# Reordering the final feed-forward-only iteration: the routing-weight transpose, the gates and the down products on PE and DVE

A Trainium2 kernel in raw Bass, reviewed for correctness before it was run.

## The reference

~~~python
import numpy as np
import jax
import jax.numpy as jnp
def _softmax(x, axis=-1):
    return jax.nn.softmax(x, axis=axis)
def _gelu(x):
    return jax.nn.gelu(x, approximate=True)
def _silu(x):
    return jax.nn.silu(x)
def _sigmoid(x):
    return jax.nn.sigmoid(x)
def _layernorm(x, axis=-1, eps=1e-05):
    m = jnp.mean(x, axis=axis, keepdims=True)
    v = jnp.var(x, axis=axis, keepdims=True)
    return (x - m) / jnp.sqrt(v + eps)
def _scatter_add(tgt, idx, src, axis=0):
    return tgt.at[idx].add(src)
def _segment_sum(src, seg, n):
    return jax.ops.segment_sum(src, seg, n)
kernel_name = 'mk_decoder_preln_d1_seqx_r4_0e5453'
def setup_inputs(seed: int=0):
    np.random.seed(seed)
    _w = jnp.asarray
    def _rec_inputs():
        import jax
        import jax.numpy as jnp
        _rk = jax.random.key(seed)
        x = 7.22e-05 + 1 * jax.random.normal(jax.random.fold_in(_rk, 1), (8, 512, 256), jnp.float32)
        _lenS = 512 - jax.random.randint(jax.random.fold_in(_rk, 7), (8,), 0, max(1, 512 // 4) + 1, jnp.int32)
        _lenS2 = 512 - jax.random.randint(jax.random.fold_in(_rk, 8), (8,), 0, max(1, 512 // 4) + 1, jnp.int32)
        _ctx_1024P = jax.random.normal(jax.random.fold_in(_rk, 11), (8, 16, 256), jnp.float32)
        _ctx_1024c = jax.random.dirichlet(jax.random.fold_in(_rk, 511), 0.3 * jnp.ones((16,), jnp.float32), (8, 512))
        _ctx_1024t = jnp.einsum('bsk,bkd->bsd', _ctx_1024c, _ctx_1024P)
        _ctx_1024t = _ctx_1024t * jax.lax.rsqrt(jnp.mean(jnp.square(_ctx_1024t)) + 1e-12) * 0.953939
        ctx_1024 = 4.13588e-05 + 0.999923 * (_ctx_1024t + 0.3 * jax.random.normal(jax.random.fold_in(_rk, 611), (8, 512, 256), jnp.float32))
        return (x, ctx_1024)
    x, ctx_1024 = _rec_inputs()
    def _L0_attn_setup():
        import jax, jax.numpy as jnp
        import numpy as np
        EMBED_DIM = 256
        NUM_HEADS = 16
        HEAD_DIM = EMBED_DIM // NUM_HEADS
        SCALING = HEAD_DIM ** (-0.5)
        key = jax.random.key(seed)
        k1, k2, k3, k4, k5 = jax.random.split(key, 5)
        B, S, E, H = (2, 512, EMBED_DIM, NUM_HEADS)
        x = jax.random.normal(k1, (B, S, E), dtype=jnp.float32)
        W_A = jax.random.normal(k2, (H, E), dtype=jnp.float32) * E ** (-0.5)
        W_V = jax.random.normal(k3, (E, E), dtype=jnp.float32) * E ** (-0.5)
        W_O = jax.random.normal(k4, (E, E), dtype=jnp.float32) * E ** (-0.5)
        b_O = jax.random.normal(k5, (E,), dtype=jnp.float32) * 0.01
        return {'x': x, 'W_A': W_A, 'W_V': W_V, 'W_O': W_O, 'b_O': b_O}
    _L0_attn_all = _L0_attn_setup()
    _L0_attn_in = {k: v for k, v in _L0_attn_all.items() if k in ('W_A', 'W_V', 'W_O', 'b_O')}
    del _L0_attn_all
    def _L0_xattn_setup():
        import jax, jax.numpy as jnp
        import numpy as np
        B, S, D_IN, D_OUT = (4, 512, 256, 256)
        USE_MASK = True
        key = jax.random.key(seed)
        ks = jax.random.split(key, 6)
        return {'inputs_for_keys': jax.random.normal(ks[0], (B, S, D_IN), jnp.float32), 'inputs_for_values': jax.random.normal(ks[1], (B, S, D_IN), jnp.float32), 'inputs_for_queries': jax.random.normal(ks[2], (B, S, D_IN), jnp.float32), 'WK': jax.random.normal(ks[3], (D_IN, D_OUT), jnp.float32) * 0.1, 'WV': jax.random.normal(ks[4], (D_IN, D_OUT), jnp.float32) * 0.1, 'WQ': jax.random.normal(ks[5], (D_IN, D_OUT), jnp.float32) * 0.1}
    _L0_xattn_all = _L0_xattn_setup()
    _L0_xattn_in = {k: v for k, v in _L0_xattn_all.items() if k in ('WK', 'WV', 'WQ')}
    del _L0_xattn_all
    def _L0_ffn_setup():
        import jax, jax.numpy as jnp
        import numpy as np
        HIDDEN = 256
        N_ROUTED = 16
        N_SHARED = 2
        TOP_K = 2
        MID_R = HIDDEN // 4
        MID_S = HIDDEN // 2
        key = jax.random.key(seed)
        ks = jax.random.split(key, 8)
        s = 0.02
        return {'x': jax.random.normal(ks[0], (2, 256, HIDDEN), dtype=jnp.float32), 'router_w': jax.random.normal(ks[1], (HIDDEN, N_ROUTED), dtype=jnp.float32) * s, 'wg_r': jax.random.normal(ks[2], (N_ROUTED, HIDDEN, MID_R), dtype=jnp.float32) * s, 'wu_r': jax.random.normal(ks[3], (N_ROUTED, HIDDEN, MID_R), dtype=jnp.float32) * s, 'wd_r': jax.random.normal(ks[4], (N_ROUTED, MID_R, HIDDEN), dtype=jnp.float32) * s, 'wg_s': jax.random.normal(ks[5], (N_SHARED, HIDDEN, MID_S), dtype=jnp.float32) * s, 'wu_s': jax.random.normal(ks[6], (N_SHARED, HIDDEN, MID_S), dtype=jnp.float32) * s, 'wd_s': jax.random.normal(ks[7], (N_SHARED, MID_S, HIDDEN), dtype=jnp.float32) * s}
    _L0_ffn_all = _L0_ffn_setup()
    _L0_ffn_in = {k: v for k, v in _L0_ffn_all.items() if k in ('router_w', 'wg_r', 'wu_r', 'wd_r', 'wg_s', 'wu_s', 'wd_s')}
    del _L0_ffn_all
    return {'x': x, 'ctx_1024': ctx_1024, 'L0_attn_W_A': _L0_attn_in['W_A'], 'L0_attn_W_V': _L0_attn_in['W_V'], 'L0_attn_W_O': _L0_attn_in['W_O'], 'L0_attn_b_O': _L0_attn_in['b_O'], 'L0_xattn_WK': _L0_xattn_in['WK'], 'L0_xattn_WV': _L0_xattn_in['WV'], 'L0_xattn_WQ': _L0_xattn_in['WQ'], 'L0_ffn_router_w': _L0_ffn_in['router_w'], 'L0_ffn_wg_r': _L0_ffn_in['wg_r'], 'L0_ffn_wu_r': _L0_ffn_in['wu_r'], 'L0_ffn_wd_r': _L0_ffn_in['wd_r'], 'L0_ffn_wg_s': _L0_ffn_in['wg_s'], 'L0_ffn_wu_s': _L0_ffn_in['wu_s'], 'L0_ffn_wd_s': _L0_ffn_in['wd_s']}
def reference(x, ctx_1024, L0_attn_W_A, L0_attn_W_V, L0_attn_W_O, L0_attn_b_O, L0_xattn_WK, L0_xattn_WV, L0_xattn_WQ, L0_ffn_router_w, L0_ffn_wg_r, L0_ffn_wu_r, L0_ffn_wd_r, L0_ffn_wg_s, L0_ffn_wu_s, L0_ffn_wd_s):
    import jax
    import jax.numpy as jnp
    def _L0_attn_ref(x, W_A, W_V, W_O, b_O):
        import jax, jax.numpy as jnp
        import numpy as np
        EMBED_DIM = 256
        NUM_HEADS = 16
        HEAD_DIM = EMBED_DIM // NUM_HEADS
        SCALING = HEAD_DIM ** (-0.5)
        B, S, E = x.shape
        H, D = (NUM_HEADS, HEAD_DIM)
        z = jnp.einsum('bse,he->bsh', x, W_A) * SCALING
        z = jax.nn.softmax(z, axis=1)
        zp = jnp.transpose(z, (0, 2, 1))
        i = jnp.arange(S)[:, None]
        j = jnp.arange(S)[None, :]
        idx = (i - j) % S
        tril = (j <= i).astype(x.dtype)
        roll = zp[:, :, idx] * tril
        v = jnp.einsum('bse,fe->bsf', x, W_V).reshape(B, S, H, D)
        out = jnp.einsum('bhij,bjhd->bihd', roll, v).reshape(B, S, E)
        return jnp.einsum('bse,fe->bsf', out, W_O) + b_O
    def _L0_xattn_ref(inputs_for_keys, inputs_for_values, inputs_for_queries, WK, WV, WQ):
        import jax, jax.numpy as jnp
        import numpy as np
        B, S, D_IN, D_OUT = (4, 512, 256, 256)
        USE_MASK = True
        K = jnp.einsum('bsd,de->bse', inputs_for_keys, WK)
        V = jnp.einsum('bsd,de->bse', inputs_for_values, WV)
        Q = jnp.einsum('bsd,de->bse', inputs_for_queries, WQ)
        dk = jnp.asarray(K.shape[2], jnp.float32)
        score = jnp.einsum('bqd,bkd->bqk', Q, K) / jnp.sqrt(dk)
        if USE_MASK:
            q_idx = jnp.arange(S)[:, None]
            k_idx = jnp.arange(S)[None, :]
            mask = jnp.where(k_idx > q_idx, -jnp.inf, 0.0).astype(score.dtype)
            score = score + mask[None, :, :]
        soft_score = jax.nn.softmax(score, axis=-1)
        return jnp.einsum('bqk,bkd->bqd', soft_score, V)
    def _L0_ffn_ref(x, router_w, wg_r, wu_r, wd_r, wg_s, wu_s, wd_s):
        import jax, jax.numpy as jnp
        import numpy as np
        HIDDEN = 256
        N_ROUTED = 16
        N_SHARED = 2
        TOP_K = 2
        MID_R = HIDDEN // 4
        MID_S = HIDDEN // 2
        orig_shape = x.shape
        flat = x.reshape(-1, orig_shape[-1])
        gs = jnp.einsum('td,ndm->tnm', flat, wg_s)
        us = jnp.einsum('td,ndm->tnm', flat, wu_s)
        out = jnp.einsum('tnm,nmd->td', jax.nn.silu(gs) * us, wd_s)
        logits = (flat @ router_w).astype(jnp.float32)
        probs = jax.nn.softmax(logits, axis=-1)
        weights, indices = jax.lax.top_k(probs, TOP_K)
        weights = weights / (weights.sum(axis=-1, keepdims=True) + 1e-09)
        weights = weights.astype(x.dtype)
        comb = jnp.sum(jax.nn.one_hot(indices, N_ROUTED, dtype=x.dtype) * weights[..., None], axis=1)
        g = jnp.einsum('td,edm->tem', flat, wg_r)
        u = jnp.einsum('td,edm->tem', flat, wu_r)
        h = jax.nn.silu(g) * u
        h = h * comb[:, :, None]
        out = out + jnp.einsum('tem,emd->td', h, wd_r)
        return out.reshape(orig_shape)
    x = x + _L0_attn_ref(_layernorm(x, axis=-1), L0_attn_W_A, L0_attn_W_V, L0_attn_W_O, L0_attn_b_O)
    x = x + _L0_xattn_ref(_layernorm(x, axis=-1), ctx_1024, ctx_1024, L0_xattn_WK, L0_xattn_WV, L0_xattn_WQ)
    x = x + _L0_ffn_ref(_layernorm(x, axis=-1), L0_ffn_router_w, L0_ffn_wg_r, L0_ffn_wu_r, L0_ffn_wd_r, L0_ffn_wg_s, L0_ffn_wu_s, L0_ffn_wd_s)
    return x
_drawn_inputs = setup_inputs
def setup_inputs(seed=0):
    import zlib
    import numpy as np
    out = dict(_drawn_inputs(seed))
    spreads = {}
    factors = {'L0_attn_b_O': 8.0,
     'L0_ffn_router_w': 8.0,
     'L0_ffn_wg_r': 8.0,
     'L0_ffn_wu_r': 8.0,
     'L0_ffn_wd_r': 8.0,
     'L0_ffn_wg_s': 4.813,
     'L0_ffn_wu_s': 4.722,
     'L0_ffn_wd_s': 4.782}
    for name, (base, spread) in spreads.items():
        noise = np.random.default_rng([zlib.crc32(name.encode()), seed]).standard_normal(out[name].shape)
        drawn = base * np.exp(spread * noise) if base else spread * noise
        out[name] = jnp.asarray(drawn.astype(out[name].dtype))
    for name, factor in factors.items():
        out[name] = (out[name] * factor).astype(out[name].dtype)
    return out
~~~

## The kernel before

This version passed the check below.

Parts that the change does not touch are left out, as marked.

~~~python
from contextlib import ExitStack
import concourse.bass as bass
from concourse import mybir
P = 128
ALU = mybir.AluOpType
ACT = mybir.ActivationFunctionType
AX = mybir.AxisListType
F32 = mybir.dt.float32
F16 = mybir.dt.float16
BF16 = mybir.dt.bfloat16
U32 = mybir.dt.uint32
I32 = mybir.dt.int32
B, S, E = 8, 512, 256
H, D = 16, 16
NE, MR = 16, 64
C = S // P
K2 = E // P
NSH = 2
PAIRS = NE * MR // P
MID = NSH + PAIRS
PAD = P
ZROW = PAD + S
EPS = 1e-5
NEG = -1e30
SLOTS = 3
X_H = 256.0
X_W = 64.0
X_Z = 4096.0
X_V = 16.0
X_MIX = 64.0
X_QK = 1024.0
X_Q = 256.0
X_VX = 16.0
X_P = 4096.0
X_MID = 16.0
TURNED = ["mix.0", "mix.1", "combT", "h2.0", "h2.1", "pt0", "pt1", "pt2", "pt3", "h3.0", "h3.1", "h1.0", "h1.1", "none"]
SCORE = ["z", "g0", "g1", "g2", "s0", "s1", "g3", "s2", "g4", "s3", "g5", "g6", "g7", "g8", "g9", "none"]
ROWS = (["logit", "v0", "v2", "u0", "o0", "o2", "u1", "u2", "u3", "u4", "p0", "u5", "p1", "u6", "p2", "u7"]
        + ["p3", "u8", "u9", "none"])
AHEAD = 3
CONTEXT_AT = {4: (3, (0, 1)), 5: (3, (2, 3)), 6: (4, (0, 1)), 7: (4, (2, 3)), 8: (5, (0, 1, 2, 3))}
SAME_PAIR = {5: 2, 6: 4, 7: 6}
CONTEXT_IN = {2: 6, 3: 7}
UNITS = 4
# ... lines 45 to 49 left out
class Banks:
# ... lines 51 to 66 left out
    def reach(self, eng, signal, it, use=None):
        key = (id(eng), signal is self.ready)
        at = self.reached.get(key, 0)
        to = len(self.order) if use is None else self.order.index(use)
        if to > at:
            eng.wait_ge(signal.sem, signal.at(it, at))
            eng.sem_inc(signal.sem, to - at)
        self.reached[key] = 0 if use is None else to + 1
    def fill(self, pe, it, use):
        self.reach(pe, self.ready, it, use)
# ... lines 77 to 86 left out
def decoder_layer(nc, x, ctxT, wa, wv, wo, bo, wq, wk, wvx, rw, gu_s, wd_s, gu_r, wd_r, out):
    with ExitStack() as ctx:
        def sb(name, shape, dt=F32):
            return ctx.enter_context(nc.sbuf_tensor(name, shape, dt))
        def bank(name, shape=(P, 512), dt=F32):
            return ctx.enter_context(nc.psum_tensor(name, list(shape), dt))
        def sem(name):
            return ctx.enter_context(nc.semaphore(name))
# ... lines 95 to 106 left out
        NS, NR = 2 * NSH * P, 2 * PAIRS * P
# ... lines 108 to 184 left out
        EARLY, MIDDLE = names.index("wk") + 1, names.index("rw")
# ... lines 186 to 192 left out
        for name, _, _, k, n in loads:
            if name in borrowed:
                buffer, c = borrowed[name]
                flat = buffer[:, c:c + k * n // E].rearrange("p c e -> p (c e)")
            else:
                flat = stage[:, at:at + k * n]
                at += k * n
# ... lines 200 to 215 left out
        comb_dram = nc.dram_tensor("comb_scratch", [NE, S], F32, kind="Internal").ap()
        q_dram = nc.dram_tensor("q_scratch", [B, P, 2 * K2 * S], F16, kind="Internal").ap()
        v_dram = nc.dram_tensor("v_scratch", [B, P, 2 * C * E], F16, kind="Internal").ap()
        z_dram = nc.dram_tensor("z_scratch", [B, 2 * H, ZROW], F16, kind="Internal").ap()
# ... lines 220 to 277 left out
        y_ready = sig("y_ready", 1)
        y_taken = sig("y_taken", 1, 2)
        def hold(eng, signal, value):
            eng.wait_ge(signal.sem, value)
# ... lines 282 to 304 left out
        def _(sp):
# ... lines 306 to 309 left out
            def load_context(n):
                if n >= 2:
                    sp.wait_ge(c_split.sem, c_split.at(n - 2 if n < B - 1 else n - 1, K2))
                sp.dma_start(cT_ins[n], ctxT[n].rearrange("(k p) s -> p k s", p=P)).then_inc(c_loaded[n], 16)
            def store_context(n):
# ... lines 315 to 336 left out
            def iteration(it, f, m, d, n, c=None):
# ... lines 338 to 382 left out
                if d:
                    sp.wait_ge(y_taken.sem, y_taken.at(it - 2, 1))
                    sp.dma_start(out[it - 2].rearrange("(c p) e -> p c e", p=P), x_out[:]).then_inc(y_stored.sem, 16)
            iteration(0, True, False, False, True)
# ... lines 387 to 391 left out
        def _(pool):
# ... lines 393 to 428 left out
            def iteration(it, f, m, d, n, c=None):
# ... lines 430 to 460 left out
                for j in range(MID):
# ... lines 462 to 465 left out
                    if first and j in (0, 2):
                        part_context_columns(4 + j // 2)
                    if n and j == (4 if d else 5 if m else 1):
                        reciprocal_deviation(it + 1, 0)
                    if m and j == (8 if first else 6):
                        reciprocal_deviation(it - 1, 2)
            reciprocal_deviation(0, 0)
            iterations(pool, iteration, 0)
        @block.scalar
        def _(act):
# ... lines 476 to 488 left out
            def part_turned(it, b, dst, hi, use, scale=1.0, reverse=False):
                for k in range(K2):
                    act.wait_ge(turned.ready.sem, turned.is_ready(it, f"{use}.{k}"))
                    src = turned.bank(f"{use}.{k}")[:]
                    act.activation(dst[:, 0, k], backwards(src) if reverse else src, ACT.Copy,
                                   scale=scale).then_inc(hi.sem, 1)
            def take_mix(b, g):
# ... lines 496 to 534 left out
            def iteration(it, f, m, d, n, c=None):
# ... lines 536 to 569 left out
                if c is not None:
                    part_context_columns(c)
                for j in range(AHEAD):
                    if c is not None and j == 1:
                        part_context(c, range(UNITS))
# ... lines 575 to 581 left out
                if m:
                    part_turned(it, it - 1, h2T, h2T_hi, "h2")
                    exp_scores(it, it - 1, 0)
                    exp_scores(it, it - 1, 1)
                for j in range(AHEAD, MID):
                    if d:
                        part_mid(it - 2, j - 1)
                        tanh(it, it - 2, j)
                    if m and j < C + AHEAD:
                        part_prob(it, it - 1, j - AHEAD)
                        if j - 1 < C:
                            exp_scores(it, it - 1, j - 1)
                    if first and j == AHEAD:
                        part_context_columns(4)
                    if first and j in CONTEXT_AT:
# ... lines 597 to 614 left out
        def _(dve):
# ... lines 616 to 618 left out
            for n in range(3):
                dve.sem_inc(h_ready[n].sem, 1)
            dve.sem_inc(y_taken.sem, 2)
            def part_weights(some):
                for i in some:
# ... lines 624 to 651 left out
            def part_turned(it, b, dst, hi, use, reverse=False):
                for k in range(K2):
                    turned.take(dve, it, f"{use}.{k}")
                    dve.wait_ge(hi.sem, hi.at(b, k + 1))
                    src = turned.bank(f"{use}.{k}")[:]
                    dve.tensor_tensor(dst[:, 1, k], backwards(src) if reverse else src, dst[:, 0, k],
                                      ALU.subtract).then_inc(turned.taken.sem, 1)
            def part_values(it, b, c):
# ... lines 660 to 695 left out
                dve.scalar_tensor_tensor(x_res[:, c], rows.bank(f"p{c}")[:, 0:E], s_rsum[:, c:c + 1], x_res[:, c],
                                         ALU.mult, ALU.add).then_inc(rows.taken.sem, 1)
            def gate(it, b, j):
                to = gated[:, j % SLOTS]
                score.take(dve, it, f"g{j}")
                rows.take(dve, it, f"u{j}")
                dve.wait_ge(tanh_done.sem, tanh_done.at(b, j + 1))
                dve.scalar_tensor_tensor(to, to, 1.0, score.bank(f"g{j}")[:], ALU.add,
                                         ALU.mult).then_inc(score.taken.sem, 1)
                dve.wait_ge(score.taken.sem, score.is_taken(it, f"g{j}"))
                if j >= NSH:
                    loaded = comb_loaded[2 * (j - NSH) // PAIRS]
                    dve.wait_ge(loaded.sem, loaded.at(b, 32))
                    dve.tensor_tensor(to, to, comb_rows[:, j - NSH], ALU.mult).then_inc(opened.sem, 1)
                    dve.wait_ge(opened.sem, opened.at(b, j - NSH + 1))
                dve.wait_ge(rows.ready.sem, rows.is_ready(it, f"u{j}"))
                dve.scalar_tensor_tensor(to, to, X_MID / (2 * (X_H * X_W) ** 2), rows.bank(f"u{j}")[:], ALU.mult,
                                         ALU.mult).then_inc(rows.taken.sem, 1)
                dve.wait_ge(rows.taken.sem, rows.is_taken(it, f"u{j}"))
                dve.sem_inc(gated_done.sem, 1)
            def route(it, b):
                rows.take(dve, it, "logit")
                dve.wait_ge(rows.ready.sem, rows.is_ready(it, "logit"))
                dve.tensor_scalar(logit[:], rows.bank("logit")[:, 0:C * NE].rearrange("p (c e) -> p c e", c=C),
                                  1 / (X_H * X_W), None, ALU.mult).then_inc(rows.taken.sem, 1)
                hold(dve, rows.taken, rows.is_taken(it, "logit"))
                for c in range(C):
                    last = dve.max(top[:, c], logit[:, c])
                last.then_inc(topped.sem, 1)
                hold(dve, topped, topped.at(b, 1))
                for c in range(C):
                    last = dve.max_index(top_i[:, c], top[:, c], logit[:, c])
                last.then_inc(top_found.sem, 1)
                dve.tensor_tensor(e2_in[:], top[:, :, 1], top[:, :, 0], ALU.subtract).then_inc(shifted.sem, 1)
                dve.tensor_tensor(l_shift[:], logit[:], top[:, :, 0:1].to_broadcast([P, C, NE]),
                                  ALU.subtract).then_inc(shifted.sem, 1)
                dve.wait_ge(top_found.sem, top_found.at(b, 1))
                dve.tensor_copy(top_f[:], top_i[:, :, 0:2]).then_inc(weighed.sem, 1)
            def weigh(b):
                dve.wait_ge(l_exped.sem, l_exped.at(b, 2))
                dve.reduce_sum(l_sum[:], l_exp[:], AX.X).then_inc(weighed.sem, 1)
                dve.tensor_scalar(w_one[:], e2[:], 1.0, None, ALU.add).then_inc(weighed.sem, 1)
                dve.wait_ge(weighed.sem, weighed.at(b, 3))
                dve.scalar_tensor_tensor(w_den[:], l_sum[:], 1e-9, w_one[:], ALU.mult, ALU.add).then_inc(weighed.sem, 1)
                dve.wait_ge(weighed.sem, weighed.at(b, 4))
                dve.reciprocal(w_1[:], w_den[:]).then_inc(weighed.sem, 1)
                dve.wait_ge(weighed.sem, weighed.at(b, 5))
                dve.tensor_tensor(w_2[:], w_1[:], e2[:], ALU.mult).then_inc(weighed.sem, 1)
                dve.wait_ge(weighed.sem, weighed.at(b, 6))
                for c in range(C):
                    dve.tensor_scalar(comb1[:, c], expert_no[:], top_f[:, c, 0:1], w_1[:, c:c + 1],
                                      ALU.is_equal, ALU.mult)
                    last = dve.tensor_scalar(comb2[:, c], expert_no[:], top_f[:, c, 1:2], w_2[:, c:c + 1],
                                             ALU.is_equal, ALU.mult)
                last.then_inc(weighed.sem, 1)
                dve.wait_ge(weighed.sem, weighed.at(b, 7))
                dve.tensor_tensor(comb[:], comb1[:], comb2[:], ALU.add).then_inc(weighed.sem, 1)
            def take_comb(it):
                turned.take(dve, it, "combT")
                dve.wait_ge(turned.ready.sem, turned.is_ready(it, "combT"))
                dve.tensor_copy(combT[:], turned.bank("combT")[0:NE, :]).then_inc(turned.taken.sem, 1)
            def x_statistics(b):
                dve.wait_ge(x_loaded.sem, x_loaded.at(b, 16))
                aggregate(b, 0, statistics(0, x_in, range(C)))
            def iteration(it, f, m, d, n, c=None):
                first = f and m and not d
                if first:
                    part_context(1, (0, 1))
                    part_weights(range(10, 12))
                    part_context(1, (2, 3))
                    part_weights(range(12, len(pieces)))
                if f:
                    score.take(dve, it, "z")
                    dve.wait_ge(score.ready.sem, score.is_ready(it, "z"))
                    dve.reduce_max(z_nmax[:], score.bank("z")[0:H, :], AX.X, negate=True).then_inc(z_maxed.sem, 1)
                    dve.wait_ge(z_maxed.sem, z_maxed.at(it, 1))
                    dve.tensor_scalar(z_bias[:], z_nmax[:], D ** -0.5 / (X_H * X_W), None,
                                      ALU.mult).then_inc(z_maxed.sem, 1)
                if d:
                    route(it, it - 2)
                    if not m:
                        score.take(dve, it, "g0")
                        rows.take(dve, it, "u0")
                if f:
                    dve.wait_ge(z_exped.sem, z_exped.at(it, 1))
                    dve.reciprocal(z_rsum[:], z_sum[:]).then_inc(score.taken.sem, 1)
                if d:
                    weigh(it - 2)
                if f:
                    part_values(it, it, 0)
                if m:
                    part_turned(it, it - 1, mixT, mixT_hi, "mix")
                if f:
                    part_values(it, it, 2)
                if f and not m:
                    part_context(0, (0, 1))
                    x_statistics(1)
                    part_context(0, (2, 3))
                    normalise(1, 0, 0, x_in, h1)
                    part_weights(range(MIDDLE, 10))
                if d and m:
                    take_comb(it)
                if d:
                    gate(it, it - 2, 0)
                if m:
                    dve.wait_ge(x_biased.sem, x_biased.at(it - 1, 1))
                    dve.wait_ge(x_kept.sem, x_kept.at(it - 2, 1))
                    for k in range(0, C, 2):
                        rows.take(dve, it, f"o{k}")
                        dve.wait_ge(rows.ready.sem, rows.is_ready(it, f"o{k}"))
                        dve.scalar_tensor_tensor(x_res[:, k:k + 2],
                                                 rows.bank(f"o{k}")[:].rearrange("p (c e) -> p c e", c=2),
                                                 1 / (X_MIX * X_W), x_bo[:, k:k + 2], ALU.mult,
                                                 ALU.add).then_inc(rows.taken.sem, 1)
                        hold(dve, rows.taken, rows.is_taken(it, f"o{k}"))
                        last = statistics(1, x_res, range(k, k + 2))
                    aggregate(it - 1, 1, last)
                if d and not m:
                    take_comb(it)
                if c is not None:
                    part_context(c, range(UNITS))
                if d:
                    gate(it, it - 2, 1)
                if first:
                    part_context(2, (0, 1))
                if m:
                    normalise(it - 1, it, 1, x_res, h2)
                if first:
                    part_context(2, (2, 3))
                if d:
                    gate(it, it - 2, 2)
                if m:
                    part_turned(it, it - 1, h2T, h2T_hi, "h2")
                    for k in range(2):
                        score_max(it, it - 1, k)
                    for k in range(2):
                        score_sum(it, it - 1, k)
                for j in range(AHEAD, MID):
                    if d:
                        gate(it, it - 2, j)
                    if m:
                        at = j - AHEAD
                        if not d and at < C:
                            part_prob(it, it - 1, at)
                        if 0 <= at - 1 < C:
                            attended(it, at - 1)
                        if 0 <= at - 2 < C - 1:
                            hold(dve, rows.taken, rows.is_taken(it, f"p{at - 2}"))
                            statistics(2, x_res, [at - 2])
                        if d and at < C:
                            part_prob(it, it - 1, at)
                        if j - 1 < C:
                            score_max(it, it - 1, j - 1)
                            score_sum(it, it - 1, j - 1)
                        if at == C:
                            hold(dve, rows.taken, rows.is_taken(it, "p3"))
                            aggregate(it - 1, 2, statistics(2, x_res, [C - 1]))
                        if at == C + 1:
                            normalise(it - 1, it, 2, x_res, h3)
                    if first and j in CONTEXT_AT:
                        part_context(*CONTEXT_AT[j])
                    if n and m:
                        if j == 5:
                            x_statistics(it + 1)
                        if j == C + AHEAD:
                            normalise(it + 1, it, 0, x_in, h1)
                if not d:
                    for banks in (score, rows):
                        banks.reach(dve, banks.taken, it)
                if m:
                    part_turned(it, it - 1, h3T, h3T_hi, "h3")
                if n:
                    part_turned(it, it + 1, h1T, h1T_hi, "h1", reverse=True)
                if d:
                    dve.wait_ge(x_kept.sem, x_kept.at(it - 2, 1))
                    dve.wait_ge(y_ready.sem, y_ready.at(it - 2, 1))
                    for g in range(2):
                        last = dve.scalar_tensor_tensor(
                            x_out[:, 2 * g:2 * g + 2], wide[:, g].rearrange("p (c e) -> p c e", c=2),
                            1 / (X_MID * X_W), x_out[:, 2 * g:2 * g + 2], ALU.mult, ALU.add)
                    last.then_inc(y_taken.sem, 1)
                for banks in (turned, score, rows) if d else (turned,):
                    banks.reach(dve, banks.taken, it)
            x_statistics(0)
            part_weights(range(2))
            normalise(0, -1, 0, x_in, h1, first=True)
            part_weights(range(2, EARLY))
            part_turned(-1, 0, h1T, h1T_hi, "h1", reverse=True)
            turned.reach(dve, turned.taken, -1)
            part_product()
            part_weights(range(EARLY, MIDDLE))
            iteration(0, True, False, False, True)
            iterations(dve, iteration)
        @block.tensor
        def _(pe):
            turned.begin(pe, turned.ready, "h1.0")
            for banks in (score, rows):
                pe.sem_inc(banks.ready.sem, len(banks.order))
            pe.wait_ge(const_made, 9)
            def turn(it, use, src):
                for k in range(K2):
                    turned.fill(pe, it, f"{use}.{k}")
                    for c in range(C):
                        last = pe.transpose(turned.bank(f"{use}.{k}")[:, P * c:P * c + P], src[:, c, P * k:P * k + P],
                                            ident[:])
                    last.then_inc(turned.ready.sem, 1)
            def project(it, use, src, w):
                rows.fill(pe, it, use)
                for c in range(2):
                    at = P * (int(use[-1]) + c)
                    for k in range(K2):
                        last = three_passes(pe, rows.bank(use)[:, E * c:E * c + E], parts(src, k, slice(at, at + P)),
                                            parts(w, k, slice(None)), start=(k == 0), stop=(k == K2 - 1))
                last.then_inc(rows.ready.sem, 1)
            def context(n, units):
                if 0 in units:
                    pe.wait_ge(c_split.sem, c_split.at(n, K2))
                for u in units:
                    if ctx_taken.at(n, u - 1) > 0:
                        pe.wait_ge(ctx_taken.sem, ctx_taken.at(n, u - 1))
                    for c in range(2):
                        for k in range(K2):
                            if u < K2:
                                if c:
                                    continue
                                last = three_passes(pe, wide[:, u], parts(w_qk, k, slice(P * u, P * u + P)),
                                                    parts(cTs[n % 2], k, slice(None)), start=(k == 0),
                                                    stop=(k == K2 - 1))
                            else:
                                at = P * (2 * (u - K2) + c)
                                last = three_passes(pe, wide[:, u % 2, E * c:E * c + E],
                                                    parts(cTs[n % 2], k, slice(at, at + P)),
                                                    parts(w_vx, k, slice(None)), start=(k == 0), stop=(k == K2 - 1))
                    last.then_inc(ctx_ready.sem, 1)
            def toeplitz(it, b, g):
                if g == 0:
                    pe.wait_ge(toep_loaded.sem, toep_loaded.at(b, 32))
                    pe.wait_ge(rows.taken.sem, rows.is_taken(it - 1, "v2"))
                    pe.wait_ge(y_taken.sem, y_taken.at(b, -1))
                for n in range(H // 2):
                    head = H // 2 * g + n
                    acc = wide[:, g, C * D * n:C * D * (n + 1)].rearrange("p (c d) -> p c d", c=C)
                    for delta in range(C):
                        last = three_passes(pe, acc[:, delta:C, :], parts(toep, head, slice(P * delta, P * delta + P)),
                                            parts(val, slice(0, C - delta), slice(D * head, D * head + D)),
                                            start=(delta == 0), stop=(delta == C - 1), skip_group_check=True)
                last.then_inc(mix_ready.sem, 1)
            def scores(it, c):
                n = P * (c + 1)
                to = score.bank(f"s{c}")
                score.fill(pe, it, f"s{c}")
                for k in range(K2):
                    three_passes(pe, to[:, 0:n], parts(qT, k, slice(P * c, P * c + P)), parts(h2T, k, slice(0, n)),
                                 start=(k == 0), stop=False, skip_group_check=True)
                pe.matmul(to[:, n - P:n], ident16[:], future[:], start=False, stop=True,
                          skip_group_check=True).then_inc(score.ready.sem, 1)
            def turn_probs(it, b, c):
                turned.fill(pe, it, f"pt{c}")
                pe.wait_ge(prob_ready.sem, prob_ready.at(b, c + 1))
                for t in range(c + 1):
                    last = pe.transpose(turned.bank(f"pt{c}")[:, P * t:P * t + P], prob[:, c % 2, P * t:P * t + P],
                                        ident[:])
                last.then_inc(turned.ready.sem, 1)
            def attend(it, c):
                rows.fill(pe, it, f"p{c}")
                pe.wait_ge(turned.taken.sem, turned.is_taken(it, f"pt{c}"))
                for t in range(c + 1):
                    last = three_passes(pe, rows.bank(f"p{c}")[:, 0:E], parts(probT, c % 2, slice(P * t, P * t + P)),
                                        parts(vx, t, slice(None)), start=(t == 0), stop=(t == c))
                last.then_inc(rows.ready.sem, 1)
            def gate_up(it, j):
                halves = ((0, score, f"g{j}"), (P, rows, f"u{j}"))
                for at, banks, use in halves[::-1] if j == AHEAD else halves:
                    banks.fill(pe, it, use)
                    for k in range(K2):
                        last = three_passes(pe, banks.bank(use)[:],
                                            parts(w_gu, k, slice(2 * P * j + at, 2 * P * j + at + P)),
                                            parts(h3T, k, slice(None)), start=(k == 0), stop=(k == K2 - 1))
                    last.then_inc(banks.ready.sem, 1)
            def turn_comb(it):
                turned.fill(pe, it, "combT")
                pe.wait_ge(weighed.sem, weighed.at(it - 2, 8))
                for c in range(C):
                    last = pe.transpose(turned.bank("combT")[0:NE, P * c:P * c + P], comb[:, c], ident[:])
                last.then_inc(turned.ready.sem, 1)
            def down(b, j):
                pe.wait_ge(mid_split.sem, mid_split.at(b, j + 1))
                for c in range(C):
                    last = three_passes(pe, wide[:, c // 2, E * (c % 2):E * (c % 2) + E],
                                        parts(mid, j % SLOTS, slice(P * c, P * c + P)), parts(w_d, j, slice(None)),
                                        start=(j == 0 and c % 2 == 0), stop=(j == MID - 1), skip_group_check=True)
                if j == MID - 1:
                    last.then_inc(y_ready.sem, 1)
            def iteration(it, f, m, d, n, c=None):
                first = f and m and not d
                if d:
                    rows.fill(pe, it, "logit")
                    pe.wait_ge(turned.taken.sem, turned.is_taken(it - 1, "h3.1"))
                    for q in range(C):
                        for k in range(K2):
                            last = three_passes(pe, rows.bank("logit")[:, NE * q:NE * q + NE],
                                                parts(h3T, k, slice(P * q, P * q + P)), parts(w_r, k, slice(None)),
                                                start=(k == 0), stop=(k == K2 - 1))
                    last.then_inc(rows.ready.sem, 1)
                if f:
                    score.fill(pe, it, "z")
                    pe.wait_ge(turned.taken.sem, turned.is_taken(it - 1, "h1.1"))
                    for k in range(K2):
                        last = three_passes(pe, score.bank("z")[0:H, :], parts(w_a, k, slice(None)),
                                            parts(h1T, k, slice(None)), start=(k == 0), stop=(k == K2 - 1))
                    last.then_inc(score.ready.sem, 1)
                if m:
                    pe.wait_ge(ctx_taken.sem, ctx_taken.at(1 if first else 5 if c == 6 else 6 if c == 7 else B - 1, UNITS))
                    toeplitz(it, it - 1, 0)
                    toeplitz(it, it - 1, 1)
                if f:
                    project(it, "v0", h1T, w_v)
                if m:
                    pe.wait_ge(mix_taken.sem, mix_taken.at(it - 1, 2))
                    turn(it, "mix", mix)
                if f:
                    project(it, "v2", h1T, w_v)
                if f and not m:
                    context(0, range(UNITS))
                if d and m:
                    turn_comb(it)
                if d:
                    gate_up(it, 0)
                if m:
                    pe.wait_ge(turned.taken.sem, turned.is_taken(it, "mix.1"))
                    project(it, "o0", mixT, w_o)
                    project(it, "o2", mixT, w_o)
                if d and not m:
                    turn_comb(it)
                if c is not None:
                    context(c, range(UNITS))
                if d:
                    gate_up(it, 1)
                if d and m:
                    if c is not None:
                        pe.wait_ge(ctx_taken.sem, ctx_taken.at(c, UNITS))
                    down(it - 2, 0)
                if d:
                    gate_up(it, 2)
                if d and not m:
                    pe.wait_ge(y_taken.sem, y_taken.at(it - 2, 0))
                    down(it - 2, 0)
                if first:
                    context(2, range(UNITS))
                if m:
                    pe.wait_ge(h_ready[1].sem, h_ready[1].at(it - 1, 1))
                    turn(it, "h2", h2)
                if d and m:
                    down(it - 2, 1)
                if m:
                    pe.wait_ge(ctx_loaded.sem, ctx_loaded.at(it - 1, 0))
                    if first:
                        pe.wait_ge(ctx_taken.sem, ctx_taken.at(0, UNITS))
                    pe.wait_ge(turned.taken.sem, turned.is_taken(it, "h2.1"))
                    scores(it, 0)
                    scores(it, 1)
                for j in range(AHEAD, MID):
                    if d:
                        gate_up(it, j)
                    if m:
                        at = j - AHEAD
                        if d and 0 <= at - 1 < C:
                            attend(it, at - 1)
                        if at < C:
                            turn_probs(it, it - 1, at)
                        if j - 1 < C:
                            scores(it, j - 1)
                        if not d and 0 <= at - 1 < C:
                            attend(it, at - 1)
                    if first and j in CONTEXT_AT:
                        context(*CONTEXT_AT[j])
                    if d and m and j <= C:
                        down(it - 2, j - 1)
                    if d and (not m or j > C + 1):
                        down(it - 2, j - 2)
                if m:
                    pe.wait_ge(h_ready[2].sem, h_ready[2].at(it - 1, 1))
                    turn(it, "h3", h3)
                if d:
                    down(it - 2, MID - 2)
                if n:
                    pe.wait_ge(h_ready[0].sem, h_ready[0].at(it + 1, 1))
                    turn(it, "h1", h1)
                if d:
                    down(it - 2, MID - 1)
                if f and not m:
                    context(1, range(UNITS))
                for banks in (turned, score, rows):
                    banks.reach(pe, banks.ready, it)
            pe.wait_ge(h_ready[0].sem, h_ready[0].at(0, 1))
            turn(-1, "h1", h1)
            turned.reach(pe, turned.ready, -1)
            pe.wait_ge(w_lo, EARLY)
            for n in range(K2):
                for k in range(K2):
                    last = three_passes(pe, wide[:, n, 0:E], parts(w_q, k, slice(P * n, P * n + P)),
                                        parts(w_k, k, slice(None)), start=(k == 0), stop=(k == K2 - 1))
                last.then_inc(qk_product, 1)
            pe.wait_ge(w_lo, MIDDLE)
            pe.wait_ge(qk_lo, 2)
            iteration(0, True, False, False, True)
            iteration(1, True, True, False, True)
            pe.wait_ge(w_lo, len(pieces))
            for it, c in CONTEXT_IN.items():
                iteration(it, True, True, True, True, c)
            with pe.Fori(2 + len(CONTEXT_IN), B - 1) as it:
                iteration(it, True, True, True, True)
            iteration(B - 1, True, True, True, False)
            iteration(B, False, True, True, False)
            iteration(B + 1, False, False, True, False)
def kernel(x, ctx_1024, L0_attn_W_A, L0_attn_W_V, L0_attn_W_O, L0_attn_b_O, L0_xattn_WK, L0_xattn_WV,
           L0_xattn_WQ, L0_ffn_router_w, L0_ffn_wg_r, L0_ffn_wu_r, L0_ffn_wd_r, L0_ffn_wg_s, L0_ffn_wu_s,
           L0_ffn_wd_s):
    import numpy as np
    import concourse.bacc as bacc
    from concourse.bass_utils import run_bass_kernel_spmd
    def gate_up_columns(g, u):
        n, d, m = g.shape
        g, u = (np.transpose(np.asarray(w), (1, 0, 2)).reshape(d, n * m // P, 1, P) for w in (g, u))
        return np.ascontiguousarray(np.concatenate([g, u], axis=2).reshape(d, 2 * n * m))
    arrays = {
        "x": np.asarray(x),
        "ctxT": np.ascontiguousarray(np.transpose(np.asarray(ctx_1024), (0, 2, 1))),
        "wa": np.ascontiguousarray(np.asarray(L0_attn_W_A).T),
        "wv": np.ascontiguousarray(np.asarray(L0_attn_W_V).T),
        "wo": np.ascontiguousarray(np.asarray(L0_attn_W_O).T),
        "bo": np.asarray(L0_attn_b_O),
        "wq": np.ascontiguousarray(np.asarray(L0_xattn_WQ).T),
        "wk": np.ascontiguousarray(np.asarray(L0_xattn_WK).T),
        "wvx": np.asarray(L0_xattn_WV),
        "rw": np.asarray(L0_ffn_router_w),
        "gu_s": gate_up_columns(L0_ffn_wg_s, L0_ffn_wu_s),
        "wd_s": np.asarray(L0_ffn_wd_s).reshape(-1, E),
        "gu_r": gate_up_columns(L0_ffn_wg_r, L0_ffn_wu_r),
        "wd_r": np.asarray(L0_ffn_wd_r).reshape(-1, E),
    }
    nc = bacc.Bacc("TRN2", target_bir_lowering=False, num_devices=1)
    args = [nc.dram_tensor(f"in_{n}", a.shape, mybir.dt.from_np(a.dtype), kind="ExternalInput").ap()
            for n, a in arrays.items()]
    out = nc.dram_tensor("out_0", (B, S, E), F32, kind="ExternalOutput").ap()
    decoder_layer(nc, *args, out)
    r = run_bass_kernel_spmd(nc, [{f"in_{n}": a for n, a in arrays.items()}], core_ids=[0])
    return r.results[0]["out_0"]
~~~

## The change

The last iteration, `iteration(B + 1, False, False, True, False)`, runs only the mixture-of-experts stage of the last batch, so there is little other work to hide its routing chain. The change lets PE run `gate_up(it, 1)` while DVE is still computing the combine weights, and only then transpose them with `turn_comb`. DVE takes the transposed weights before `gate(it, it - 2, 0)`, so that their trip through DRAM starts sooner. The first two down products move one step earlier, with `down(it - 2, 0)` before `gate_up(it, 2)` and `down(it - 2, 1)` right after it.

~~~diff
--- before.py
+++ after.py
@@ -792,11 +792,10 @@
                     x_statistics(1)
                     part_context(0, (2, 3))
                     normalise(1, 0, 0, x_in, h1)
                     part_weights(range(MIDDLE, 10))
-                if d and m:
+                if d:
                     take_comb(it)
-                if d:
                     gate(it, it - 2, 0)
                 if m:
                     dve.wait_ge(x_biased.sem, x_biased.at(it - 1, 1))
                     dve.wait_ge(x_kept.sem, x_kept.at(it - 2, 1))
@@ -809,10 +808,8 @@
                                                  ALU.add).then_inc(rows.taken.sem, 1)
                         hold(dve, rows.taken, rows.is_taken(it, f"o{k}"))
                         last = statistics(1, x_res, range(k, k + 2))
                     aggregate(it - 1, 1, last)
-                if d and not m:
-                    take_comb(it)
                 if c is not None:
                     part_context(c, range(UNITS))
                 if d:
                     gate(it, it - 2, 1)
@@ -1024,23 +1021,24 @@
                 if m:
                     pe.wait_ge(turned.taken.sem, turned.is_taken(it, "mix.1"))
                     project(it, "o0", mixT, w_o)
                     project(it, "o2", mixT, w_o)
+                if c is not None:
+                    context(c, range(UNITS))
+                if d:
+                    gate_up(it, 1)
                 if d and not m:
                     turn_comb(it)
-                if c is not None:
-                    context(c, range(UNITS))
-                if d:
-                    gate_up(it, 1)
+                    pe.wait_ge(y_taken.sem, y_taken.at(it - 2, 0))
+                    down(it - 2, 0)
                 if d and m:
                     if c is not None:
                         pe.wait_ge(ctx_taken.sem, ctx_taken.at(c, UNITS))
                     down(it - 2, 0)
                 if d:
                     gate_up(it, 2)
                 if d and not m:
-                    pe.wait_ge(y_taken.sem, y_taken.at(it - 2, 0))
-                    down(it - 2, 0)
+                    down(it - 2, 1)
                 if first:
                     context(2, range(UNITS))
                 if m:
                     pe.wait_ge(h_ready[1].sem, h_ready[1].at(it - 1, 1))
@@ -1070,9 +1068,9 @@
                     if first and j in CONTEXT_AT:
                         context(*CONTEXT_AT[j])
                     if d and m and j <= C:
                         down(it - 2, j - 1)
-                    if d and (not m or j > C + 1):
+                    if d and j > (C + 1 if m else AHEAD):
                         down(it - 2, j - 2)
                 if m:
                     pe.wait_ge(h_ready[2].sem, h_ready[2].at(it - 1, 1))
                     turn(it, "h3", h3)
~~~

## The check

The check is the build for the chip, then a run in the instruction-level simulator with its race detector on. The run must end, and the outputs must be finite and agree with the reference within bounds. The ways it can end:

A. it passes
B. a data race: two accesses to the same memory (SBUF, PSUM or DRAM) that nothing orders, a PSUM bank conflict among them
C. a semaphore race: a wait that different increments can meet, or an increment or clear that is not ordered with a wait and can change what the wait sees
D. deadlock or hang: instructions wait on each other for ever, whether the build finds the cycle, the simulator stops, or the run times out
E. NaN or inf turns up in an output or on the way
F. wrong values: finite, but they differ from the reference by more than the check allows
G. a read of memory that was never written or still holds another tile's data, or an access out of bounds
H. the build refuses the kernel: no space, an operand or instruction that the hardware rules do not allow, or a check of the builder such as low-precision accumulation
I. the chip stops the program with an error

## The review, before the run

Every changed condition resolves to the old order when `m` is true. With `d and m`, DVE still runs `take_comb` then `gate(0)`. PE still runs `turn_comb` before `gate_up(it, 0)`, and `j > C + 1` is unchanged. Only `iteration(B + 1, …)` has `d` without `m`, so the review is about that trip.

**Down products.** The new order is 0 after `gate_up(1)`, 1 after `gate_up(2)`, then `j - 2` for j = 4..9, giving 2..7. The calls after the loop give 8 and 9. Each index occurs once and in order, so the `start` and `stop` flags are unchanged. Safe.

**`wide` reuse.** `pe.wait_ge(y_taken.sem, y_taken.at(it - 2, 0))` moved together with `down(it - 2, 0)`. It depends on the previous trip's output step. Safe.

**`mid` ring.** `down(0)` and `down(1)` wait on `mid_split` for gates 0 and 1, and PE has issued both of those gate_ups by then. Safe in itself.

**Numerics, shapes and layouts.** These are untouched.

**PE and DVE order around `combT`.** This is the doubtful place. PE now runs `gate_up(0)`, `gate_up(1)`, `turn_comb`. DVE now runs `take_comb`, `gate(0)`, `gate(1)`. `take_comb` blocks on `turned.is_ready(it, "combT")`, so PE must finish `gate_up(1)` while DVE has not started `gate(0)`.

The body of `fill` is partly left out, but its rule can be inferred. `wide` takes two of the eight PSUM banks. The order lists are padded with "none" to 14, 16 and 20, which fits two alternating banks each for `turned`, `score` and `rows`. A fill of use n must therefore wait until use n-2 is taken, meaning a taken count of at least n-1.

The early `score.take(dve, it, "g0")` and `rows.take(dve, it, "u0")` under `if not m` confirm this. They exist so that PE can fill past the skipped `z`, `v0` and `v2`.

Counts relative to this trip:

- `score`: z=0, g0=1, g1=2. The early take skips `z`, so taken is 1. Filling g0 needs 0 and filling g1 needs 1. Both pass.
- `rows`: logit=0, v0=1, v2=2, u0=3, o0=4, o2=5, u1=6. `route` takes `logit`, giving 1. The early take of u0 skips v0 and v2, giving 3.
- Filling u0 needs v0 taken, count 2. It passes.
- Filling u1 needs o0 taken, count 5. The count is 3.

The count moves from 3 to 4 only at the last `scalar_tensor_tensor` of `gate(0)`, through `.then_inc(rows.taken.sem, 1)`. It moves from 4 to 6 only at `rows.take(dve, it, "u1")` inside `gate(1)`, where `reach` skips o0 and o2. Both come after `take_comb` in DVE's program order, and no other visible code performs these increments.

So PE stops in `gate_up(it, 1)` at `banks.fill(pe, it, "u1")`, waiting for DVE. DVE stops in `take_comb`, waiting for the transpose that PE issues after `gate_up(1)`. This is a cycle.

The old order had none. PE transposed before `gate_up(1)`, and DVE ran `gate(0)`, `take_comb`, `gate(1)`, so each wait had its producer ahead of it.

A u0 tile also sits untaken in the other `rows` bank, and u1 shares its bank with `logit`. The data of `logit` is already gone, but the counted order still requires the skipped o0 to be accounted for. An early `rows.take` cannot supply that, because u0 has to be taken first.

The place that deserves the least trust is `take_comb` before `gate(0)` against `turn_comb` after `gate_up(1)`. The only escape would be a left-out `fill` that does not wait by list position, and the early takes speak against that.

Chances: A 4, B 1, C 1, D 92, E 0, F 1, G 1, H 0, I 0 (percent).

Forecast: D

## The result

The version deadlocked.

~~~text
DeadlockException: Deadlock detected!
simulate(): machine quiescent with 30 timeline(s) still parked — deadlock:
  core 0 I-1502: parked on SemWait { wait: SyncWait { sync_type: semaphore, id: 197, ant_name: Some("gated_done"), wait_mode: sem_ge_imm, wait_value: Some(71), wait_reg: None }, receive_overhead_ns: 8 }
  core 0 I-1504: parked on DeviceAcquire { device: Engine { engine: Activation, component: WAIT_STAGE }, role: OTHER, parts: DeviceParts { mask: 65535, mode: 0 } }
  core 0 I-282: parked on SemWait { wait: SyncWait { sync_type: semaphore, id: 101, ant_name: Some("turned_taken"), wait_mode: sem_ge_imm, wait_value: Some(143), wait_reg: None }, receive_overhead_ns: 0 }
  core 0 I-3506: parked on SemWait { wait: SyncWait { sync_type: semaphore, id: 100, ant_name: Some("turned_ready"), wait_mode: sem_ge_imm, wait_value: Some(143), wait_reg: None }, receive_overhead_ns: 7 }
  core 0 I-3508: parked on DeviceAcquire { device: Engine { engine: DVE, component: WAIT_STAGE }, role: OTHER, parts: DeviceParts { mask: 65535, mode: 0 } }
  core 0 I-3510: parked on DeviceAcquire { device: Engine { engine: DVE, component: WAIT_STAGE }, role: OTHER, parts: DeviceParts { mask: 65535, mode: 0 } }
  core 0 I-697: parked on SemWait { wait: SyncWait { sync_type: semaphore, id: 198, ant_name: Some("mid_hi"), wait_mode: sem_ge_imm, wait_value: Some(71), wait_reg: None }, receive_overhead_ns: 35 }
  core 0 I-699: parked on DeviceAcquire { device: Engine { engine: Pool, component: WAIT_STAGE }, role: OTHER, parts: DeviceParts { mask: 65535, mode: 0 } }
  core 0 I-701: parked on DeviceAcquire { device: Engine { engine: Pool, component: WAIT_STAGE }, role: OTHER, parts: DeviceParts { mask: 65535, mode: 0 } }
  core 0 I-703: parked on DeviceAcquire { device: Engine { engine: Pool, component: WAIT_STAGE }, role: OTHER, parts: DeviceParts { mask: 65535, mode: 0 } }
  core 0 I-705: parked on DeviceAcquire { device: Engine { engine: Pool, component: WAIT_STAGE }, role: OTHER, parts: DeviceParts { mask: 65535, mode: 0 } }
  core 0 I-707: parked on DeviceAcquire { device: Engine { engine: Pool, component: WAIT_STAGE }, role: OTHER, parts: DeviceParts { mask: 65535, mode: 0 } }
  core 0 I-709: parked on DeviceAcquire { device: Engine { engine: Pool, component: WAIT_STAGE }, role: OTHER, parts: DeviceParts { mask: 65535, mode: 0 } }
  core 0 I-711: parked on DeviceAcquire { device: Engine { engine: Pool, component: WAIT_STAGE }, role: OTHER, parts: DeviceParts { mask: 65535, mode: 0 } }
[cut]
~~~

## The repair

A later version passed the same check. Against the failing version:

~~~diff
--- before.py
+++ after.py
@@ -773,34 +773,39 @@
                                       ALU.mult).then_inc(z_maxed.sem, 1)
                 if d:
                     route(it, it - 2)
                     if not m:
                         score.take(dve, it, "g0")
                         rows.take(dve, it, "u0")
                 if f:
                     dve.wait_ge(z_exped.sem, z_exped.at(it, 1))
                     dve.reciprocal(z_rsum[:], z_sum[:]).then_inc(score.taken.sem, 1)
+                if d and not m:
+                    gate(it, it - 2, 0)
+                    score.take(dve, it, "g1")
+                    rows.take(dve, it, "u1")
                 if d:
                     weigh(it - 2)
                 if f:
                     part_values(it, it, 0)
                 if m:
                     part_turned(it, it - 1, mixT, mixT_hi, "mix")
                 if f:
                     part_values(it, it, 2)
                 if f and not m:
                     part_context(0, (0, 1))
                     x_statistics(1)
                     part_context(0, (2, 3))
                     normalise(1, 0, 0, x_in, h1)
                     part_weights(range(MIDDLE, 10))
                 if d:
                     take_comb(it)
+                if d and m:
                     gate(it, it - 2, 0)
                 if m:
                     dve.wait_ge(x_biased.sem, x_biased.at(it - 1, 1))
                     dve.wait_ge(x_kept.sem, x_kept.at(it - 2, 1))
                     for k in range(0, C, 2):
                         rows.take(dve, it, f"o{k}")
                         dve.wait_ge(rows.ready.sem, rows.is_ready(it, f"o{k}"))
                         dve.scalar_tensor_tensor(x_res[:, k:k + 2],
                                                  rows.bank(f"o{k}")[:].rearrange("p (c e) -> p c e", c=2),
~~~

## Which parts matter

Each of these was run through the same check:

- only the part of the repair at lines 782 to 782 (from `if d:`) of the failing version: failed with a data race ("PsumBankConflict: PSUM bank conflict (core 0): DVE READ(score1) and the earlier PE WRITE(score1) both use PSUM bank 3, partitions 0-31, and nothing orders them: the earlier instruction is PE instruction #5014 and engine DVE is only synchronized with PE instructions through #4996. Two engines may not access one 2048-byte PSUM bank within the same 32-partition quadrant at the same time, reads included and whether or not their bytes overlap (here partitions 0-127 on PE and 0-127 on DVE): the bank is one single-ported RAM per partition and the hardware does ")
- only the part of the repair at lines 798 to 798 (from `gate(it, it - 2, 0)`) of the failing version: deadlocked, as before

## Why

**Which trip.** The change alters only trips with `d` and without `m`. That is one trip, `iteration(B + 1, False, False, True, False)`, so `it` is 9 and the batch is 7.

The message agrees. `TURNED` has 14 entries and the code also uses trip -1, so trip 9 starts at 14 × 10 = 140. `combT` has index 2, so its ready count is 143, the value awaited on `turned_ready`. `gated_done` is awaited at 71, which is 10 × 7 + 1: the first gate of batch 7 never finished.

**The cycle in code order.**

- PE runs `gate_up(it, 0)`, then `gate_up(it, 1)`, then `turn_comb(it)`.
- DVE runs `route`, the early takes of `g0` and `u0`, `weigh`, then `take_comb(it)`, then `gate(it, it - 2, 0)`, and later `gate(it, it - 2, 1)`.

The two-bank rule is inferred, since the body of `fill` is partly left out: use n may be written once n-1 uses have been taken. In `ROWS`, `logit` is 0, `u0` is 3, `o0` is 4, `o2` is 5 and `u1` is 6, so `u1` needs a count of 5.

`route` brings the count to 1. The early `rows.take(dve, it, "u0")` skips `v0` and `v2` and brings it to 3. The next steps are the end of `gate(0)`, giving 4, and `rows.take(dve, it, "u1")`, which skips `o0` and `o2` and gives 6. Both stand after `take_comb` on DVE.

So PE waits in the fill of `u1`, ahead of `turn_comb`. DVE waits in `take_comb` on `turned.is_ready(it, "combT")`, ahead of the gates that would release PE. The entries for `gated_done` 71, `mid_hi` 71 and `turned_taken` 143 are waits on work that follows from these two.

In the passing version PE transposed before `gate_up(1)`, and DVE ran `gate(0)`, `take_comb`, `gate(1)`, so no cycle closed.

**The repair.** For the last trip it puts `gate(it, it - 2, 0)`, then `score.take(dve, it, "g1")` and `rows.take(dve, it, "u1")`, before `weigh`. Gate 0 is a shared expert (`j < NSH`), so it needs no combine weights. The rows count reaches 6 before DVE comes to `take_comb`, PE passes `u1` and transposes, and `take_comb` completes. This cures the cycle. The added `if d and m:` drops the old call of gate 0 on that trip.

**The parts.** Both are needed.

- With only the early block, gate 0 runs twice. The run fails with a PSUM bank conflict on `score1` between a DVE read and a PE write. The full repair has the same early block and is clean, so the second gate 0 causes the conflict. The likeliest form is that it reads the bank of `g0` while PE already writes `g2` there, or that its extra increments skew later counts.
- With only `if d and m:`, gate 0 is absent from the last trip, nothing moves the count past 3 before `take_comb`, and the run deadlocks as before.

By the visible `reach`, `score.take(dve, it, "g1")` adds no increment at that point, since 2 is not greater than 2. Its removal alone was not run.

The moved `down` calls are kept by the repair and have no part in the fault.

**Not settled.** The message is cut, and no printed entry shows PE's park. Its place in the fill of `u1` rests on the counts. The exact pair of uses in the bank conflict is not named either.

## On a chip

The fault would hang a chip too: the two engines' instruction streams wait on semaphores that neither can raise. The Trainium skill's "Debugging Trainium Hangs" page names an unsatisfiable set of semaphore waits as a usual cause of kernel hangs and says that an execute which outlives its timeout returns `NRT_TIMEOUT` or status 1204. No chip run is shown.

## The review in hindsight

The review forecast the deadlock and named the cycle that the result supports. The deciding step was to isolate the one trip with `d` and without `m` and count the `rows` uses there: "Filling u1 needs o0 taken, count 5. The count is 3." It then placed the two missing increments after `take_comb` on DVE.

Its remark that an early `rows.take` cannot help "because u0 has to be taken first" matches the repair. The repair runs gate 0 first and only then takes `u1`.

The two-bank rule of `fill` was inferred from bank counts and from the early takes, and the review said so. There is no real flaw to name. The tool's 143 and 71 could also have been worked out in advance from `TURNED` and `MID`.

## What to carry to other kernels

When work is moved on one engine, write both engines' orders for that trip side by side and check that each wait's producer comes before anything on the other engine that waits back. In a ring counted by list position, skipped uses must still be accounted for, so find which instruction advances the count past them and where it stands relative to the new blocking wait. Do this for prologue and epilogue trips on their own, since a reorder that is harmless in the steady state can close a cycle there. When the cure moves a call earlier, remove the old call for the same trip: the run that kept both calls traded the deadlock for a PSUM bank conflict.
